# Six graph layers over 50000 nodes: mean aggregation, GRU and convolutions

A Trainium2 kernel in raw Bass, and a series of changes to it. Each change is traced through the code, then its result is given.

The kernel runs six phases, L0 to CV3; each first sums neighbour rows into an HBM table with indirect DMAs and then makes a dense pass over 98 blocks of 512 rows. In the dense pass SP loads and stores blocks, PE transposes and multiplies, ACT evaluates activations and squares, DVE does norms and residuals, and Pool computes powers, operands and seeds. Blocks live in rooms of one SBUF `arena`, grouped into rings of R = 6 or S = 3 rooms and indexed by `k.slot` or `k.s3`. Every stage has a semaphore that rises by one per block, and `after` waits for a block's count. `steps` skews the pipeline: in step k each call works on a block a fixed number of places behind k, or one ahead for SP's `load`.

## The inputs

The reference program's inputs, by name, type and shape:

~~~text
x: float32 [50000, 128]
src: int32 [62500]
dst: int32 [62500]
L0_gnn_Wl: float32 [128, 128]
L0_gnn_bl: float32 [128]
L0_gnn_Wr: float32 [128, 128]
L0_gnn_br: float32 [128]
L1_gnn_W_msg: float32 [128, 128]
L1_gnn_b_msg: float32 [128]
L1_gnn_w_ih: float32 [384, 128]
L1_gnn_w_hh: float32 [384, 128]
L1_gnn_b_ih: float32 [384]
L1_gnn_b_hh: float32 [384]
L1_gnn_ln_gamma: float32 [128]
L1_gnn_ln_beta: float32 [128]
L2_gnn_w_self: float32 [128, 128]
L2_gnn_b_self: float32 [128]
L2_gnn_w_neigh: float32 [128, 128]
L2_gnn_b_neigh: float32 [128]
L3_gnn_W1: float32 [128, 128]
L3_gnn_b1: float32 [128]
L3_gnn_W2: float32 [128, 128]
L3_gnn_b2: float32 [128]
L3_gnn_W3: float32 [128, 128]
L3_gnn_b3: float32 [128]
~~~

## The kernel

This version passes the check below. Parts that the changes do not touch are left out, as marked.

~~~python
from contextlib import ExitStack
import concourse.bass as bass
from concourse import mybir
ALU = mybir.AluOpType
ACT = mybir.ActivationFunctionType
AX = mybir.AxisListType
F32 = mybir.dt.float32
F16 = mybir.dt.float16
BF16 = mybir.dt.bfloat16
I32 = mybir.dt.int32
P = 128
D = 128
N = 50000
E = 62500
A = 4
BLK = P * A
NB = -(-N // BLK)
LAST = N - BLK
SHIFT = ((NB - 1) * BLK - LAST) // A
COLS = NB * A
R = 6
S = 3
EP = 125
EJ = E // EP
C = 4
G2 = 2 * C
PR = 8
MAXR = -(-EJ // (2 * PR))
KP = MAXR * 2 * PR
MAXT = -(-E // (P * G2))
KC = MAXT * G2
TRASH = N
ZROWS = 6
ROWS = 396 * P
BIG = float(1 << 24)
FILL = -2.0 * BIG
HOT = 5
HJ = 25
L0, L1, L2, CV1, CV2, CV3 = range(6)
PHASES = 6
LN_EPS = 1e-5
NORM_EPS = {L0: 1e-6, CV1: 1e-8, CV2: 1e-8}
STAGES = {
# ... lines 44 to 86 left out
def base(stage, ph):
    return NB * sum(q < ph for q in STAGES[stage])
STORES = {L0: 2, L1: 2, L2: 2, CV1: 3, CV2: 2, CV3: 1}
NORMED = (L0, L1, L2, CV3)
FINAL = {L0: 6, L1: 9, L2: 5, CV1: 5, CV2: 5, CV3: 5}
DEPTH = 3
def stores_before(ph, slot):
    return 16 * sum(STORES[q] for q in range(ph)) * len(range(slot, NB, R))
def build(nc, x, src, dst, Wl, bl, Wr, br, W_msg, b_msg, w_ih, w_hh, b_ih, b_hh, gamma, beta,
          w_self, b_self, w_neigh, b_neigh, W1, b1, W2, b2, W3, b3, out):
    with ExitStack() as ctx:
        def sb(name, shape, dt=F32):
            return ctx.enter_context(nc.sbuf_tensor(name, shape, dt))
        def sem(name):
            return ctx.enter_context(nc.semaphore(name))
        def table(name, rows):
            return nc.dram_tensor(name, [rows, D], F32, kind="Internal").ap()
        x1, x2, y3, h1, y4, y5 = (table(n, N) for n in ("x1", "x2", "y3", "h1", "y4", "y5"))
        sums = [table("sum_even", ROWS), table("sum_odd", ROWS)]
        lists = nc.dram_tensor("lists", [P * KC + P * KP, 2], I32, kind="Internal").ap()
        OWN = [x, x1, x2, y3, h1, y3]
        SOURCE = [x, x1, x2, y3, y4, y5]
        RESULT = [x1, x2, y3, y4, y5, out]
# ... lines 110 to 125 left out
        BIAS = {L0: bl_, L2: bself_, CV1: bc1_, CV2: bc2_, CV3: bc3_}
# ... lines 127 to 135 left out
        SCALE = {L0: inv_s, L2: inv_d, CV1: dis, CV2: dis, CV3: dis}
        SEED = {L0: own_n, L1: own_n, L2: own_n1, CV1: own_n1, CV2: own_n1}
# ... lines 138 to 142 left out
        before = sb("before", [P, P])
        ROOMS = 3 * R + 13 * S
        arena = sb("arena", [P, ROOMS, BLK])
        at = [0]
        def ring(n):
            at[0] += n
            return arena[:, at[0] - n:at[0], :]
        own, own_T, extra = ring(R), ring(R), ring(R)
        sm, scaled, gT = ring(S), ring(S), ring(S)
        u, r, res = ring(S), ring(S), ring(S)
        result, seed, update = ring(S), ring(S), ring(S)
        new, kept, state, cand = ring(S), ring(S), ring(S), ring(S)
        at[0] = 0
        def prep(k):
            at[0] += 1
            assert at[0] <= ROOMS
            return arena[:, at[0] - 1, 0:k]
        def prep2(k):
            at[0] += 2
            assert at[0] <= ROOMS
            return arena[:, at[0] - 2:at[0], :].rearrange("p a k -> p (a k)")[:, 0:k]
        raw = arena[:, ROOMS - 3:ROOMS, :].rearrange("p a k -> p (a k)")[:, 0:9 * D].rearrange("p (i d) -> p i d", d=D)
        src_i, dst_i = prep(EJ).bitcast(I32), prep(EJ).bitcast(I32)
        src_f, dst_f, differ, place_f = prep(EJ), prep(EJ), prep(EJ), prep(EJ)
# ... lines 167 to 215 left out
        bank = [ctx.enter_context(nc.psum_tensor(f"bank{i}", [P, BLK], F32)) for i in range(8)]
# ... lines 217 to 233 left out
            def __init__(self, b, slot, turn):
                self.b, self.slot, self.turn = b, slot % R, turn
                self.s3 = self.slot % S
                self.two = self.slot % 2
            def back(self, n):
                return Blk(self.b - n, self.slot - n, self.turn + (self.slot - n) // R)
            def exists(self):
                return not isinstance(self.b, int) or 0 <= self.b < NB
            def last(self):
                return isinstance(self.b, int) and self.b == NB - 1
        landed = [[sem(f"landed{ph}_{g}") for g in range(2)] for ph in range(PHASES)]
        def after(eng, name, ph, k):
            if k.exists():
                eng.wait_ge(stage[name], k.b + (base(name, ph) + 1))
        def after_stores(eng, ph, k):
            if k.exists():
                eng.wait_ge(stored[k.slot], (k.turn + 1) * (16 * STORES[ph]) + stores_before(ph, k.slot))
        def after_loads(eng, ph, k):
            eng.wait_ge(loaded[k.slot], (k.turn + 1) * 32 + 32 * ph * len(range(k.slot, NB, R)))
        def alone(eng):
            eng.sem_inc(s_alone, 1)
        def rows_of(t, k):
            first = LAST if k.last() else k.b * BLK
            return t[bass.ds(first, BLK), :].rearrange("(p a) d -> p (a d)", a=A)
        def col(t, k, a):
            return t[:, bass.ds(k.b * A + a, 1)]
        def cols(t, k):
            return t[:, bass.ds(k.b * A, A)].unsqueeze(2).to_broadcast([P, A, D])
        def each(i):
            return rows_bc[:, i, :].unsqueeze(1).to_broadcast([P, A, D])
        def sub(t, a):
            return t[:, a * D:(a + 1) * D]
        def v3(t):
            return t.rearrange("p (a d) -> p a d", a=A)
        def product_bank(ph, k):
            return bank[4 + (k.s3 if ph in (CV1, CV2) else k.two)]
        def steps(eng, body, depth):
            first = -(-(depth + S) // R)
            whole = (NB - 2) // R
            for n in range(first * R):
                body(Blk(n, n, n // R))
            with eng.Fori(first, whole) as q:
                for slot in range(R):
                    body(Blk(q * R + slot, slot, q))
            for n in range(whole * R, NB + depth):
                body(Blk(n, n, n // R))
        block = ctx.enter_context(nc.Block())
        @block.sync
        def _(sp):
# ... lines 283 to 312 left out
            def load(ph, k):
                for name in {L0: ("residual",), L1: ("turned", "own_message"), L2: ("turned", "own_ready"),
                             CV1: ("own_ready",), CV2: ("residual",), CV3: ("own_ready",)}[ph]:
                    after(sp, name, ph, k.back(R))
                    alone(sp)
                sp.dma_start(own[:, k.slot, :], rows_of(OWN[ph], k)).then_inc(loaded[k.slot], 16)
                after(sp, "turned" if ph == L1 else "prescaled", ph, k.back(S))
                alone(sp)
                sp.dma_start(sm[:, k.s3, :], rows_of(sums[ph % 2], k)).then_inc(loaded[k.slot], 16)
            def store_h1(k):
                after(sp, "residual", CV1, k)
                alone(sp)
                sp.dma_start(rows_of(h1, k), res[:, k.s3, :]).then_inc(stored[k.slot], 16)
            def store_result(ph, k):
                if k.last():
                    after_stores(sp, ph, k.back(1))
                    if ph == CV1:
                        store_h1(k)
                after(sp, "result", ph, k)
                alone(sp)
                sp.dma_start(rows_of(RESULT[ph], k), result[:, k.s3, :]).then_inc(stored[k.slot], 16)
            def store_seed(ph, k):
                after(sp, "seeded", ph, k)
                alone(sp)
                sp.dma_start(rows_of(sums[(ph + 1) % 2], k), seed[:, k.s3, :]).then_inc(stored[k.slot], 16)
            def dense(ph):
                sp.wait_ge(s_pass_done, ph + 1)
                if ph == L0:
                    sp.wait_ge(s_roots, 1)
                load(ph, Blk(0, 0, 0))
                def step(k):
                    if not isinstance(k.b, int) or k.b + 1 < NB:
                        load(ph, k.back(-1))
                    if ph in SEED and k.back(FINAL[ph] + 2).exists():
                        store_seed(ph, k.back(FINAL[ph] + 2))
                    if k.back(FINAL[ph] + 1).exists():
                        store_result(ph, k.back(FINAL[ph] + 1))
                    if ph == CV1 and k.back(FINAL[ph]).exists() and not k.back(FINAL[ph]).last():
                        store_h1(k.back(FINAL[ph]))
                steps(sp, step, FINAL[ph] + DEPTH)
            for ph in range(PHASES):
                dense(ph)
            for slot in range(R):
                sp.wait_ge(stored[slot], stores_before(PHASES, slot))
        @block.gpsimd
        def _(pool):
# ... lines 359 to 391 left out
            def deal(q, g, first=False):
# ... lines 393 to 400 left out
                for j in range(PR):
                    pool.indirect_dma_start(lists, bass.IndirectOffsetOnAxis(ap=deal_now[:, g, j:j + 1], axis=0),
                                            pairs_now[:, g, j, :], None).then_inc(s_dealt[g], 16)
            deal(0, 0, first=True)
            deal(0, 1, first=True)
# ... lines 406 to 422 left out
            def add(ph, q, g, first=False):
# ... lines 424 to 431 left out
                for c in range(C):
                    pool.indirect_dma_start(sums[ph % 2], bass.IndirectOffsetOnAxis(ap=to_now[:, room, c:c + 1], axis=0),
                                            rows_sum[:, room, c, :], None, compute_op=ALU.add).then_inc(added[ph], 16)
            def aggregate(ph):
                if ph == L0:
                    pool.wait_ge(s_zeroed, 32)
                else:
                    for slot in range(R):
                        pool.wait_ge(stored[slot], stores_before(ph, slot))
                gather(ph, 0, 0)
                gather(ph, 0, 1)
# ... lines 443 to 451 left out
                pool.memset(pass_mark[:, :], 0.0).then_inc(s_pass_done, 1)
            def power(ph, k, out_, in_, i, needs, gives):
                after(pool, needs, ph, k)
                pool.tensor_tensor(out_[:, k.slot, :], in_[:, k.slot, :], powers[:, i, :], ALU.pow).then_inc(stage[gives], 1)
            def prescale(k):
                after(pool, "own_added", L0, k)
                after(pool, "turned", L0, k.back(S))
                pool.tensor_tensor(v3(scaled[:, k.s3, :]), v3(sm[:, k.s3, :]), cols(SCALE[L0], k),
                                   ALU.mult).then_inc(stage["prescaled"], 1)
            def operand(ph, k):
                after_loads(pool, ph, k)
                after(pool, "residual", ph, k.back(R))
                if ph == L2:
                    pool.tensor_tensor(v3(extra[:, k.slot, :]), v3(own[:, k.slot, :]), each(BIAS[L2]),
                                       ALU.add).then_inc(stage["own_ready"], 1)
                    return
                pool.tensor_tensor(v3(extra[:, k.slot, :]), v3(own[:, k.slot, :]), cols(dis_inv, k),
                                   ALU.mult).then_inc(stage["own_ready"], 1)
            def seeds(ph, k):
                after(pool, "result", ph, k)
                after_stores(pool, ph, k.back(S))
                pool.tensor_tensor(v3(seed[:, k.s3, :]), v3(result[:, k.s3, :]), cols(SEED[ph], k),
                                   ALU.mult).then_inc(stage["seeded"], 1)
            def dense(ph):
                def step(k):
                    j = k.back(FINAL[ph] - 1)
                    if ph in NORMED and j.exists():
                        power(ph, j, rs, ve, 0, "var_eps", "rstd")
                    if k.exists():
                        if ph == L0:
                            prescale(k)
                        if ph in (L2, CV1, CV3):
                            operand(ph, k)
                    if ph == L0 and k.back(3).exists():
                        power(ph, k.back(3), nrm, ss, 1, "squared", "norm")
                    if ph in SEED and k.back(FINAL[ph] + 1).exists():
                        seeds(ph, k.back(FINAL[ph] + 1))
                    if ph in (CV1, CV2) and k.back(3).exists():
                        power(ph, k.back(3), nrm, ss, 1, "squared", "norm")
                steps(pool, step, FINAL[ph] + DEPTH)
            def dense_gru(k):
                if k.back(7).exists():
                    power(L1, k.back(7), rs_1, ve_1, 0, "var_eps1", "rstd1")
                j = k.back(3)
                if j.exists():
                    after_loads(pool, L1, j)
                    after(pool, "message", L1, j)
                    after(pool, "residual", L1, j.back(R))
                    pool.tensor_tensor(extra[:, j.slot, :], own[:, j.slot, :], scaled[:, j.s3, :],
                                       ALU.add).then_inc(stage["own_message"], 1)
                    after(pool, "own_message", L1, j)
                    pool.tensor_tensor(v3(extra[:, j.slot, :]), v3(extra[:, j.slot, :]), each(beta_),
                                       ALU.add).then_inc(stage["own_ready"], 1)
                j = k.back(4)
                if j.exists():
                    after(pool, "candidate", L1, j)
                    after(pool, "update", L1, j)
                    after(pool, "turned_out", L1, j)
                    after(pool, "state_turned", L1, j.back(S))
                    pool.tensor_tensor(kept[:, j.s3, :], own_T[:, j.slot, :], new[:, j.s3, :],
                                       ALU.subtract).then_inc(stage["old_less_new"], 1)
                    after(pool, "old_less_new", L1, j)
                    pool.tensor_tensor(kept[:, j.s3, :], kept[:, j.s3, :], update[:, j.s3, :],
                                       ALU.mult).then_inc(stage["kept"], 1)
                if k.back(8).exists():
                    power(L1, k.back(8), rs, ve, 0, "var_eps", "rstd")
# ... lines 518 to 526 left out
        def _(pe):
            pe.wait_ge(s_const, 1)
            pe.wait_ge(s_row_n, 1)
            nc.tensor.transpose(bank[3][0:1, 0:P], row_n[:, :], ident[:, :]).then_inc(s_row_turned, 1)
            nc.tensor.matmul(bank[7][:, 0:1], before[:, :], row_n[:, :], start=True, stop=True, skip_group_check=True)
            nc.tensor.matmul(bank[7][:, 1:2], ones[:, :], row_n[:, :], start=True, stop=True,
# ... lines 533 to 537 left out
            def own_hist(j, slot, first=False):
                pe.wait_ge(s_own_hot, j + 1)
                nc.tensor.matmul(bank[3][:, 0:COLS], hot_lane[:, slot, :], hot_col[:, slot, :], start=first, stop=True,
                                 skip_group_check=True).then_inc(s_own_hist, 1)
# ... lines 542 to 547 left out
            def key_hist(c, slot, first=False):
                pe.wait_ge(s_key_hot, c + 1)
                for d in range(2):
                    last = nc.tensor.matmul(bank[4 + d][:, 0:COLS], hot_lane[:, 2 * slot + d, :], hot_col[:, 2 * slot + d, :],
                                            start=first, stop=True, skip_group_check=True)
                last.then_inc(s_key_hist, 1)
# ... lines 554 to 563 left out
            def sum_equal(ph, q, g, first=False):
                room = g % 2
                pe.wait_ge(matched[ph], q * 2 + (g + 1))
                pe.wait_ge(landed[ph][room], q * (16 * C) + (16 * C if g >= 0 else 0))
                if not first:
                    pe.wait_ge(rows_out[ph], q * 2 + (g - 1))
# ... lines 570 to 574 left out
            def count_keys(ph, q, g, first=False):
                if ph == L0:
                    for c in range(C):
                        key_hist(q * G2 + (g * C + c), c % 2, first=first and c == 0)
# ... lines 579 to 607 left out
            def multiply(ph, k):
                after(pe, "turned_out", ph, k)
                if ph == L0:
                    after(pe, "relued", ph, k.back(2))
                else:
                    after(pe, "residual", ph, k.back(3 if ph in (CV1, CV2) else 2))
                into = product_bank(ph, k)
                w_sum = {L0: straight[:, 1, :], L2: weights_T[:, 8, :], CV1: straight[:, 2, :], CV2: straight[:, 3, :],
                         CV3: straight[:, 4, :]}[ph]
                w_own = {L0: straight[:, 0, :], L2: weights_T[:, 7, :]}.get(ph)
                for a in range(A):
                    if ph != L2:
                        nc.tensor.matmul(sub(into, a), ident[:, :], rows_bc[:, BIAS[ph], :], start=True, stop=False)
                    if w_own is not None:
                        nc.tensor.matmul(sub(into, a), sub(own_T[:, k.slot, :], a), w_own, start=ph == L2, stop=False)
                    last = nc.tensor.matmul(sub(into, a), sub(gT[:, k.s3, :], a), w_sum, start=False, stop=True)
                last.then_inc(stage["product"], 1)
            def column_sums(k):
                after(pe, "result", L0, k)
                w = inv_n[:, 1:2] if k.last() else inv_n[:, 0:1]
                for a in range(A):
                    last = nc.tensor.matmul(bank[6][:, 0:1], sub(result[:, k.s3, :], a), w,
                                            start=isinstance(k.b, int) and k.b == 0 and a == 0, stop=True,
                                            skip_group_check=True)
                last.then_inc(stage["summed"], 1)
            def dense(ph):
                def step(k):
                    if k.back(1).exists():
                        turn(ph, k.back(1))
                    if k.back(2).exists():
                        multiply(ph, k.back(2))
                    if ph == L0 and k.back(6).exists():
                        column_sums(k.back(6))
                steps(pe, step, FINAL[ph] + DEPTH)
            def dense_gru(k):
                if k.exists():
                    after_loads(pe, L1, k)
                    after(pe, "turned_out", L1, k.back(1))
                    for a in range(A):
                        nc.tensor.transpose(sub(bank[0], a), sub(own[:, k.slot, :], a), ident[:, :])
                        last = nc.tensor.transpose(sub(bank[1], a), sub(sm[:, k.s3, :], a), ident[:, :])
                    last.then_inc(stage["turned"], 1)
                j = k.back(6)
                if j.exists():
                    after(pe, "state", L1, j)
                    after(pe, "state_out", L1, j.back(1))
                    ahead = j.back(-3)
                    after(pe, "msg_out", L1, ahead if ahead.exists() else Blk(NB - 1, NB - 1, (NB - 1) // R))
                    for a in range(A):
                        last = nc.tensor.transpose(sub(bank[3], a), sub(kept[:, j.s3, :], a), ident[:, :])
                    last.then_inc(stage["state_turned"], 1)
                j = k.back(1)
                if j.exists():
                    after(pe, "turned_out", L1, j)
                    after(pe, "message", L1, j.back(1))
                    for a in range(A):
                        last = nc.tensor.matmul(sub(bank[2], a), sub(gT[:, j.s3, :], a), weights_T[:, 0, :],
                                                start=True, stop=True)
                    last.then_inc(stage["product"], 1)
                j = k.back(3)
                if j.exists():
                    after(pe, "msg_out", L1, j)
                    x_T, m_T = own_T[:, j.slot, :], u[:, j.s3, :]
                    after(pe, "reset", L1, j.back(1))
                    nc.tensor.matmul(bank[4][:, :], weights_T[:, 1, :], m_T, start=True, stop=False)
                    nc.tensor.matmul(bank[4][:, :], weights_T[:, 4, :], x_T, start=False, stop=True)
                    after(pe, "reset_hidden", L1, j.back(1))
                    nc.tensor.matmul(bank[5][:, :], weights_T[:, 6, :], x_T, start=True, stop=True
                                     ).then_inc(stage["gates_rh"], 1)
                    after(pe, "candidate_in", L1, j.back(1))
                    nc.tensor.matmul(bank[7][:, :], weights_T[:, 3, :], m_T, start=True, stop=True)
                    after(pe, "update", L1, j.back(1))
                    nc.tensor.matmul(bank[6][:, :], weights_T[:, 2, :], m_T, start=True, stop=False)
                    nc.tensor.matmul(bank[6][:, :], weights_T[:, 5, :], x_T, start=False, stop=True
                                     ).then_inc(stage["gates_zn"], 1)
                j = k.back(2)
                if j.exists():
                    after(pe, "message", L1, j)
                    after(pe, "state_out", L1, j.back(4))
                    for a in range(A):
                        last = nc.tensor.transpose(sub(bank[3], a), sub(scaled[:, j.s3, :], a), ident[:, :])
                    last.then_inc(stage["msg_turned"], 1)
# ... lines 690 to 702 left out
        def _(act):
# ... lines 704 to 710 left out
            def group(ph, q, g, first=False):
                act.wait_ge(summed_eq[ph], q * 2 + (g + 1))
                if not first:
                    act.wait_ge(added[ph], q * (32 * C) + 16 * C * (g - 1))
                nc.scalar.copy(rows_sum[:, g, :, :].rearrange("p c d -> p (c d)"), bank[1 + g][:, :]).then_inc(rows_out[ph], 1)
# ... lines 716 to 721 left out
            def turned_out(ph, k):
                after(act, "turned", ph, k)
                if ph in (L0, L2):
                    after(act, "product", ph, k.back(R))
                    nc.scalar.copy(own_T[:, k.slot, :], bank[k.two][:, :])
                after(act, "product", ph, k.back(S))
                nc.scalar.copy(gT[:, k.s3, :], bank[2 + k.two][:, :]).then_inc(stage["turned_out"], 1)
            def prescale(ph, k):
                after_loads(act, ph, k)
                after(act, "turned", ph, k.back(S))
                for a in range(A):
                    last = nc.scalar.activation(sub(scaled[:, k.s3, :], a), sub(sm[:, k.s3, :], a), ACT.Copy,
                                                scale=col(SCALE[ph], k, a))
                last.then_inc(stage["prescaled"], 1)
            def squares(ph, k):
                after(act, "product", ph, k)
                rows = product_bank(ph, k)
                if ph == L0:
                    after(act, "residual", ph, k.back(S))
                    nc.scalar.activation(r[:, k.s3, :], rows[:, :], ACT.Relu).then_inc(stage["relued"], 1)
                    after(act, "relued", ph, k)
                    rows = r[:, k.s3, :]
                for a in range(A):
                    last = nc.scalar.activation(junk_sq[:, k.s3, a, :], sub(rows, a), ACT.Square,
                                                accum_out=ss[:, k.slot, a:a + 1])
                last.then_inc(stage["squared"], 1)
            def gelu(ph, k):
                after(act, "residual", ph, k)
                after(act, "result", ph, k.back(S))
                nc.scalar.activation(r[:, k.s3, :], res[:, k.s3, :], ACT.Gelu).then_inc(stage["gelued"], 1)
            def dense(ph):
                def step(k):
                    if ph == L0 and k.back(3).exists():
                        squares(ph, k.back(3))
                    if k.back(1).exists():
                        turned_out(ph, k.back(1))
                    if ph in (CV1, CV2) and k.back(3).exists():
                        squares(ph, k.back(3))
                    if ph in (CV1, CV2) and k.back(4).exists():
                        gelu(ph, k.back(4))
                    if ph in (L2, CV3) and k.exists():
                        prescale(ph, k)
                if ph in (CV1, CV2):
                    nc.scalar.preload_act_table(ACT.Gelu)
                steps(act, step, FINAL[ph] + DEPTH)
            def dense_gru(k):
                if k.exists():
                    after(act, "turned", L1, k)
                    after(act, "gates_zn", L1, k.back(R))
                    after(act, "old_less_new", L1, k.back(R))
                    nc.scalar.copy(own_T[:, k.slot, :], bank[0][:, :])
                    after(act, "product", L1, k.back(S))
                    nc.scalar.copy(gT[:, k.s3, :], bank[1][:, :]).then_inc(stage["turned_out"], 1)
                j = k.back(6)
                if j.exists():
                    after(act, "state_turned", L1, j)
                    after(act, "stats1", L1, j.back(S))
                    after(act, "normed1", L1, j.back(S))
                    nc.scalar.copy(state[:, j.s3, :], bank[3][:, :]).then_inc(stage["state_out"], 1)
                j = k.back(4)
                if j.exists():
                    after(act, "candidate_in", L1, j)
                    after(act, "state", L1, j.back(S))
                    nc.scalar.activation(new[:, j.s3, :], cand[:, j.s3, :], ACT.Tanh, bias=gate_c[:, 2:3]
                                         ).then_inc(stage["candidate"], 1)
                j = k.back(7)
                if j.exists():
                    after(act, "shifted1", L1, j)
                    after(act, "state_out", L1, j)
                    after(act, "result", L1, j.back(S))
                    for a in range(A):
                        last = nc.scalar.activation(sub(res[:, j.s3, :], a), sub(state[:, j.s3, :], a), ACT.Identity,
                                                    bias=nb_1[:, j.slot, a:a + 1], scale=rs_1[:, j.slot, a:a + 1])
                    last.then_inc(stage["normed1"], 1)
                j = k.back(FINAL[L1] + 1)
                if j.exists():
                    after(act, "result", L1, j)
                    after_stores(act, L1, j.back(S))
                    for a in range(A):
                        last = nc.scalar.activation(sub(seed[:, j.s3, :], a), sub(result[:, j.s3, :], a), ACT.Copy,
                                                    scale=col(SEED[L1], j, a))
                    last.then_inc(stage["seeded"], 1)
                j = k.back(3)
                if j.exists():
                    after(act, "gates_rh", L1, j)
                    after(act, "reset_hidden", L1, j.back(S))
                    nc.scalar.activation(r[:, j.s3, :], bank[4][:, :], ACT.Sigmoid, bias=gate_c[:, 0:1]
                                         ).then_inc(stage["reset"], 1)
                    after(act, "gates_zn", L1, j)
                    after(act, "kept", L1, j.back(S))
                    nc.scalar.activation(update[:, j.s3, :], bank[6][:, :], ACT.Sigmoid, bias=gate_c[:, 1:2]
                                         ).then_inc(stage["update"], 1)
                j = k.back(2)
                if j.exists():
                    after(act, "msg_turned", L1, j)
                    after(act, "gates_zn", L1, j.back(S))
                    nc.scalar.copy(u[:, j.s3, :], bank[3][:, :]).then_inc(stage["msg_out"], 1)
# ... lines 819 to 831 left out
        def _(dve):
            done = [0]
            def link(ins):
                done[0] += 1
                ins.then_inc(s_dve, 1)
                dve.wait_ge(s_dve, done[0])
            V = nc.vector
# ... lines 839 to 859 left out
            link(V.tensor_scalar(trips[:, 1:2], trips[:, 4:5], (P * G2).bit_length() - 1, None, ALU.logical_shift_right))
            V.tensor_scalar(trips[:, 2:3], trips[:, 1:2], -1.0, None, ALU.add).then_inc(s_trips, 1)
            dve.wait_ge(s_const, 1)
            link(V.tensor_copy(rank, place_i))
# ... lines 864 to 960 left out
            def count_keys(ph, q, g, first=False):
                if ph == L0:
                    for c in range(C):
                        key_hot(q * G2 + (g * C + c), c % 2, first=first and c < 2)
            def numbers():
# ... lines 966 to 976 left out
                link(V.tensor_scalar(deg_gcn[:, :], deg_d[:, :], 1.0, None, ALU.add))
                V.tensor_scalar(inv_s[:, :], deg_s[:, :], 1.0, None, ALU.max).then_inc(s_nodes, 1)
                link(V.tensor_scalar(inv_d[:, :], deg_d[:, :], 1.0, None, ALU.max))
                V.reciprocal(inv_s[:, :], inv_s[:, :])
# ... lines 981 to 985 left out
                link(V.tensor_scalar(dis_inv[:, :], dis_inv[:, :], 0.5, None, ALU.mult))
                V.reciprocal(dis[:, :], dis_inv[:, :]).then_inc(s_roots, 1)
            def stage_in(ph, q, g, first=False):
                key = 0 if ph == L0 else 1
# ... lines 990 to 994 left out
            def match(ph, q, g, first=False):
# ... lines 996 to 1010 left out
                dve.wait_ge(picked[ph], q * 8 + (4 * g + 1))
                V.tensor_scalar(pick[:, room, 1, :], n_earlier[:, room, :], 1.0, None, ALU.min).then_inc(picked[ph], 1)
                dve.wait_ge(picked[ph], q * 8 + (4 * g + 2))
                V.tensor_tensor(pick[:, room, 2, :], pick[:, room, 0, :], pick[:, room, 1, :], ALU.mult).then_inc(picked[ph], 1)
                dve.wait_ge(picked[ph], q * 8 + (4 * g + 3))
                V.tensor_tensor(pick[:, room, 0, :], pick[:, room, 2, :], key_now[:, room, :], ALU.add).then_inc(picked[ph], 1)
# ... lines 1017 to 1020 left out
            def aggregate(ph):
# ... lines 1022 to 1040 left out
                if ph == L0:
                    numbers()
            def row_stats(ph, k, rows, bn6, tag=""):
                for a in range(A):
                    last = V.bn_stats(bn6[:, k.slot, a, :], sub(rows, a))
                last.then_inc(stage["stats" + tag], 1)
            def mean_variance(ph, k, bn6, mv, tag=""):
                after(dve, "stats" + tag, ph, k)
                alone(dve)
                for a in range(A):
                    last = V.bn_aggr(mv[:, k.slot, a, :], bn6[:, k.slot, a, :])
                last.then_inc(stage["aggr" + tag], 1)
            def variance_eps(ph, k, mv, ve, tag=""):
                after(dve, "aggr" + tag, ph, k)
                V.tensor_scalar(ve[:, k.slot, :], mv[:, k.slot, :, 1], LN_EPS, None, ALU.add).then_inc(stage["var_eps" + tag], 1)
            def shift(ph, k, mv, rs, nb, tag=""):
                V.scalar_tensor_tensor(out=nb[:, k.slot, :], in0=mv[:, k.slot, :, 0], scalar=-1.0, in1=rs[:, k.slot, :],
                                       op0=ALU.mult, op1=ALU.mult).then_inc(stage["shifted" + tag], 1)
            def norm_eps(ph, k):
                after(dve, "norm", ph, k)
                V.tensor_scalar(nrm_e[:, k.slot, :], nrm[:, k.slot, :], NORM_EPS[ph], None, ALU.add).then_inc(stage["norm_eps"], 1)
            def norm_inv(ph, k):
                after(dve, "norm_eps", ph, k)
                V.reciprocal(nrm_inv[:, k.slot, :], nrm_e[:, k.slot, :]).then_inc(stage["norm_inv"], 1)
            def residual_scaled(ph, k):
                x_ = extra[:, k.slot, :] if ph == CV1 else own[:, k.slot, :]
                after(dve, "norm_inv", ph, k)
                if ph == L0:
                    after(dve, "squared", ph, k)
                    rows = r[:, k.s3, :]
                else:
                    after(dve, "product", ph, k)
                    after(dve, "gelued", ph, k.back(S))
                    rows = product_bank(ph, k)
                if ph == CV1:
                    after(dve, "own_ready", ph, k)
                    after_stores(dve, ph, k.back(S))
                for a in range(A):
                    last = V.scalar_tensor_tensor(out=sub(res[:, k.s3, :], a), in0=sub(rows, a),
                                                  scalar=nrm_inv[:, k.slot, a:a + 1], in1=sub(x_, a),
                                                  op0=ALU.mult, op1=ALU.add)
                last.then_inc(stage["residual"], 1)
            def residual(ph, k):
                after(dve, "result", ph, k.back(S))
                after(dve, "product", ph, k)
                after(dve, "own_ready", ph, k)
                V.tensor_tensor(res[:, k.s3, :], product_bank(ph, k)[:, :], extra[:, k.slot, :],
                                ALU.add).then_inc(stage["residual"], 1)
            def finish(ph, k):
                if ph in NORMED:
                    after(dve, "shifted", ph, k)
                else:
                    after(dve, "gelued", ph, k)
                if ph in SEED:
                    after(dve, "seeded", ph, k.back(S))
                if ph == L0:
                    after(dve, "summed", ph, k.back(S))
                after_stores(dve, ph, k.back(S))
                rs_ = (rsd if ph == L2 else rs)[:, k.slot, :]
                for a in range(A):
                    if ph in NORMED:
                        last = V.tensor_scalar(sub(result[:, k.s3, :], a), sub(res[:, k.s3, :], a), rs_[:, a:a + 1],
                                               nb[:, k.slot, a:a + 1], ALU.mult, ALU.add)
                    else:
                        last = V.tensor_scalar(sub(result[:, k.s3, :], a), sub(r[:, k.s3, :], a), col(dis, k, a), None, ALU.mult)
                last.then_inc(stage["result"], 1)
            def own_added(k):
                after_loads(dve, L0, k)
                for a in range(A):
                    last = V.scalar_tensor_tensor(out=sub(sm[:, k.s3, :], a), in0=sub(own[:, k.slot, :], a),
                                                  scalar=col(own_n, k, a), in1=sub(sm[:, k.s3, :], a),
                                                  op0=ALU.mult, op1=ALU.add)
                last.then_inc(stage["own_added"], 1)
            def prescale(ph, k):
                after_loads(dve, ph, k)
                after(dve, "turned", ph, k.back(S))
                for a in range(A):
                    last = V.tensor_scalar(sub(scaled[:, k.s3, :], a), sub(sm[:, k.s3, :], a), col(dis, k, a), None, ALU.mult)
                last.then_inc(stage["prescaled"], 1)
            def dense_normed(ph):
                end = FINAL[ph]
                def step(k):
                    early, late, j = k.back(end - 2), k.back(end - 1), k.back(end)
                    if ph == L0:
                        if early.exists():
                            norm_eps(ph, early)
                        if late.exists():
                            mean_variance(ph, late, bn6, mv)
                        if early.exists():
                            norm_inv(ph, early)
                        if j.exists():
                            after(dve, "rstd", ph, j)
                            shift(ph, j, mv, rs, nb)
                        if late.exists():
                            variance_eps(ph, late, mv, ve)
                        if k.exists():
                            own_added(k)
                        if early.exists():
                            residual_scaled(ph, early)
                    else:
                        if early.exists():
                            residual(ph, early)
                        if late.exists():
                            mean_variance(ph, late, bn6, mv)
                        if j.exists():
                            after(dve, "rstd", ph, j)
                            if ph == L2:
                                V.tensor_tensor(rsd[:, j.slot, :], rs[:, j.slot, :], dis[:, bass.ds(j.b * A, A)],
                                                ALU.mult).then_inc(stage["rstd_dis"], 1)
                            else:
                                shift(ph, j, mv, rs, nb)
                        if late.exists():
                            variance_eps(ph, late, mv, ve)
                        if ph == L2 and j.exists():
                            after(dve, "rstd_dis", ph, j)
                            shift(ph, j, mv, rsd, nb)
                    if j.exists():
                        finish(ph, j)
                    if early.exists():
                        after(dve, "residual", ph, early)
                        row_stats(ph, early, res[:, early.s3, :], bn6)
                steps(dve, step, end + DEPTH)
            def dense_gelu(ph):
                def step(k):
                    if k.back(4).exists():
                        norm_eps(ph, k.back(4))
                    if k.exists():
                        prescale(ph, k)
                    if k.back(4).exists():
                        norm_inv(ph, k.back(4))
                    if k.back(5).exists():
                        finish(ph, k.back(5))
                    if k.back(4).exists():
                        residual_scaled(ph, k.back(4))
                steps(dve, step, FINAL[ph] + DEPTH)
            def dense_gru(k):
                hidden, inner, outer, end = k.back(4), k.back(7), k.back(8), k.back(9)
                if hidden.exists():
                    j = hidden
# ... lines 1180 to 1182 left out
                    V.scalar_tensor_tensor(out=cand[:, j.s3, :], in0=bank[5][:, :], scalar=gate_b[:, 1, 2:3],
                                           in1=r[:, j.s3, :], op0=ALU.add, op1=ALU.mult).then_inc(stage["reset_hidden"], 1)
                if inner.exists():
                    mean_variance(L1, inner, bn6_1, mv_1, "1")
# ... lines 1187 to 1193 left out
                if outer.exists():
                    j = outer
                    after(dve, "normed1", L1, j)
                    V.tensor_tensor(v3(res[:, j.s3, :]), v3(res[:, j.s3, :]), each(gamma_), ALU.mult).then_inc(stage["scaled1"], 1)
                j = k.back(1)
                if j.exists():
# ... lines 1200 to 1206 left out
                if outer.exists():
                    j = outer
                    after(dve, "scaled1", L1, j)
                    after(dve, "own_ready", L1, j)
                    V.tensor_tensor(res[:, j.s3, :], res[:, j.s3, :], extra[:, j.slot, :], ALU.add).then_inc(stage["residual"], 1)
                if end.exists():
                    after(dve, "rstd", L1, end)
# ... lines 1214 to 1235 left out
            for ph in range(PHASES):
                if ph == L1:
                    dve.wait_ge(stage["summed"], NB)
                    V.tensor_copy(mean_col[:, :], bank[6][:, 0:1]).then_inc(s_mean, 1)
                aggregate(ph)
# ... lines 1241 to 1249 left out
_INS = ['x', 'src', 'dst', 'L0_gnn_Wl', 'L0_gnn_bl', 'L0_gnn_Wr', 'L0_gnn_br', 'L1_gnn_W_msg', 'L1_gnn_b_msg',
# ... lines 1251 to 1253 left out
def kernel(**inputs):
# ... lines 1255 to 1260 left out
    for name in _INS:
        a = _np.ascontiguousarray(inputs[name])
        arrays[f"in_{name}_dram"] = a
        args.append(nc.dram_tensor(f"in_{name}_dram", a.shape, _mybir.dt.from_np(a.dtype), kind="ExternalInput").ap())
    args.append(nc.dram_tensor("out_0_dram", (N, D), _mybir.dt.float32, kind="ExternalOutput").ap())
# ... lines 1266 to 1269 left out
~~~

## The check

Each version is built for the chip and then run in the instruction-level simulator with its race detector on. The run must end, and the outputs must be finite and agree with the reference within bounds. A version can fail by a data race (a PSUM bank conflict among them), a semaphore race, a deadlock, NaN or inf, wrong values, a read of memory that it has not written, or a refusal by the build. The simulator fills memory that was never written with NaN and refuses most reads of bytes that still belong to an earlier tile.

## Change 1, to the kernel above

~~~diff
--- before.py
+++ after.py
@@ -482,12 +482,10 @@
                             prescale(k)
                         if ph in (L2, CV1, CV3):
                             operand(ph, k)
-                    if ph == L0 and k.back(3).exists():
+                    if ph in NORM_EPS and k.back(3).exists():
                         power(ph, k.back(3), nrm, ss, 1, "squared", "norm")
                     if ph in SEED and k.back(FINAL[ph] + 1).exists():
                         seeds(ph, k.back(FINAL[ph] + 1))
-                    if ph in (CV1, CV2) and k.back(3).exists():
-                        power(ph, k.back(3), nrm, ss, 1, "squared", "norm")
                 steps(pool, step, FINAL[ph] + DEPTH)
             def dense_gru(k):
                 if k.back(7).exists():
@@ -751,12 +749,10 @@
                 nc.scalar.activation(r[:, k.s3, :], res[:, k.s3, :], ACT.Gelu).then_inc(stage["gelued"], 1)
             def dense(ph):
                 def step(k):
-                    if ph == L0 and k.back(3).exists():
+                    if ph in NORM_EPS and k.back(3).exists():
                         squares(ph, k.back(3))
                     if k.back(1).exists():
                         turned_out(ph, k.back(1))
-                    if ph in (CV1, CV2) and k.back(3).exists():
-                        squares(ph, k.back(3))
                     if ph in (CV1, CV2) and k.back(4).exists():
                         gelu(ph, k.back(4))
                     if ph in (L2, CV3) and k.exists():
@@ -1081,7 +1077,6 @@
                                                   op0=ALU.mult, op1=ALU.add)
                 last.then_inc(stage["residual"], 1)
             def residual(ph, k):
-                after(dve, "result", ph, k.back(S))
                 after(dve, "product", ph, k)
                 after(dve, "own_ready", ph, k)
                 V.tensor_tensor(res[:, k.s3, :], product_bank(ph, k)[:, :], extra[:, k.slot, :],
~~~

The change issues `squares` and `power` for CV1 and CV2 at the earlier place already used for L0, and drops the `result` wait at the head of `residual`. Two things are to be checked: whether `finish` has read `res[:, k.s3, :]` for the block three earlier before `residual` overwrites it, and whether the waits of `squares`, `power` and `seeds` form no cycle in CV1 and CV2.

In L2 `FINAL` is 5, so step k of `dense_normed` opens with `residual` for block k-3 and runs `finish` for block k-5 near its end. `finish` of block 0 is issued in step 5, with only `row_stats` of block 2 behind it. Step 6 then opens with `residual` of block 3, and both blocks use `res[:, 0, :]`. The waits ahead of that write are `residual` of block 2, issued before the `finish`, and `product` and `own_ready` of block 3. `multiply` of block 3 asks for `residual` of block 1; `operand` asks for its load. None covers `result` of block 0, so the overwrite is unordered against the read.

On a chip four `bn_stats` lie between them in VectorE's strict FIFO; the check's race rule is what breaks.

In CV1 and CV2 `squares` of block k-3 waits for `product`, which needs `turned_out` of block k-3 from ACT's step k-2 and `residual` of block k-6. `power` needs that `squared`, and `seeds` serves `finish` three blocks later. No cycle forms, but L2 comes first and races.

Verdict: it fails with a data race.

Result: the version failed with a data race.

~~~text
RaceCondition: Single-core race (core 0)
WRITE(arena) without proper synchronization with prior op READ(arena) which is DVE instruction #8391, but this WRITE is only synchronized with DVE instructions through #8390.
Prior Instruction I-17223 : DVE TensorScalarPtr wait:S[shifted]>=197 out=[dt.float32@arena_set+18432:[[29184, 128], [1, 128]]] in=[dt.float32@arena_set+16896:[[29184, 128], [1, 128]], dt.float32@rsd_set:[[24, 128], [1, 1]], dt.float32@nb_set:[[24, 128], [1, 1]]] op0=AluOpType.mult reverse0=False op1=AluOpType.add reverse1=False apply_transpose=False is_tensor_scalar_addr=False is_scalar_tensor_tensor=False is_tensor_tensor_scan=False negate_second_output=False 
[cut]
~~~

## Change 2, to the kernel above

~~~diff
--- before.py
+++ after.py
@@ -149,9 +149,12 @@
             return arena[:, at[0] - n:at[0], :]
         own, own_T, extra = ring(R), ring(R), ring(R)
         sm, scaled, gT = ring(S), ring(S), ring(S)
-        u, r, res = ring(S), ring(S), ring(S)
+        r, u, res = ring(S), ring(S), ring(S)
         result, seed, update = ring(S), ring(S), ring(S)
         new, kept, state, cand = ring(S), ring(S), ring(S), ring(S)
+        first_u, first_new = 3 * R + 4 * S, 3 * R + 9 * S
+        res_long = arena[:, first_u:first_u + R, :]
+        result_long, seed_long = arena[:, first_new:first_new + R, :], arena[:, first_new + R:first_new + 2 * R, :]
         at[0] = 0
         def prep(k):
             at[0] += 1
@@ -265,6 +268,14 @@
             return t[:, a * D:(a + 1) * D]
         def v3(t):
             return t.rearrange("p (a d) -> p a d", a=A)
+        def span(ph):
+            return S if ph == L1 else R
+        def res_of(ph, k):
+            return res[:, k.s3, :] if ph == L1 else res_long[:, k.slot, :]
+        def result_of(ph, k):
+            return result[:, k.s3, :] if ph == L1 else result_long[:, k.slot, :]
+        def seed_of(ph, k):
+            return seed[:, k.s3, :] if ph == L1 else seed_long[:, k.slot, :]
         def product_bank(ph, k):
             return bank[4 + (k.s3 if ph in (CV1, CV2) else k.two)]
         def steps(eng, body, depth):
@@ -334,7 +345,7 @@
             def store_seed(ph, k):
                 after(sp, "seeded", ph, k)
                 alone(sp)
-                sp.dma_start(rows_of(sums[(ph + 1) % 2], k), seed[:, k.s3, :]).then_inc(stored[k.slot], 16)
+                sp.dma_start(rows_of(sums[(ph + 1) % 2], k), seed_of(ph, k)).then_inc(stored[k.slot], 16)
             def dense(ph):
                 sp.wait_ge(s_pass_done, ph + 1)
                 if ph == L0:
@@ -469,8 +480,8 @@
                                    ALU.mult).then_inc(stage["own_ready"], 1)
             def seeds(ph, k):
                 after(pool, "result", ph, k)
-                after_stores(pool, ph, k.back(S))
-                pool.tensor_tensor(v3(seed[:, k.s3, :]), v3(result[:, k.s3, :]), cols(SEED[ph], k),
+                after_stores(pool, ph, k.back(span(ph)))
+                pool.tensor_tensor(v3(seed_of(ph, k)), v3(result_of(ph, k)), cols(SEED[ph], k),
                                    ALU.mult).then_inc(stage["seeded"], 1)
             def dense(ph):
                 def step(k):
@@ -626,7 +637,7 @@
                 after(pe, "result", L0, k)
                 w = inv_n[:, 1:2] if k.last() else inv_n[:, 0:1]
                 for a in range(A):
-                    last = nc.tensor.matmul(bank[6][:, 0:1], sub(result[:, k.s3, :], a), w,
+                    last = nc.tensor.matmul(bank[6][:, 0:1], sub(result_of(L0, k), a), w,
                                             start=isinstance(k.b, int) and k.b == 0 and a == 0, stop=True,
                                             skip_group_check=True)
                 last.then_inc(stage["summed"], 1)
@@ -748,7 +759,7 @@
             def gelu(ph, k):
                 after(act, "residual", ph, k)
                 after(act, "result", ph, k.back(S))
-                nc.scalar.activation(r[:, k.s3, :], res[:, k.s3, :], ACT.Gelu).then_inc(stage["gelued"], 1)
+                nc.scalar.activation(r[:, k.s3, :], res_of(ph, k), ACT.Gelu).then_inc(stage["gelued"], 1)
             def dense(ph):
                 def step(k):
                     if ph == L0 and k.back(3).exists():
@@ -1070,21 +1081,21 @@
                     rows = r[:, k.s3, :]
                 else:
                     after(dve, "product", ph, k)
-                    after(dve, "gelued", ph, k.back(S))
+                    after(dve, "gelued", ph, k.back(R))
                     rows = product_bank(ph, k)
                 if ph == CV1:
                     after(dve, "own_ready", ph, k)
-                    after_stores(dve, ph, k.back(S))
+                    after_stores(dve, ph, k.back(R))
                 for a in range(A):
-                    last = V.scalar_tensor_tensor(out=sub(res[:, k.s3, :], a), in0=sub(rows, a),
+                    last = V.scalar_tensor_tensor(out=sub(res_of(ph, k), a), in0=sub(rows, a),
                                                   scalar=nrm_inv[:, k.slot, a:a + 1], in1=sub(x_, a),
                                                   op0=ALU.mult, op1=ALU.add)
                 last.then_inc(stage["residual"], 1)
             def residual(ph, k):
-                after(dve, "result", ph, k.back(S))
+                after(dve, "result", ph, k.back(R))
                 after(dve, "product", ph, k)
                 after(dve, "own_ready", ph, k)
-                V.tensor_tensor(res[:, k.s3, :], product_bank(ph, k)[:, :], extra[:, k.slot, :],
+                V.tensor_tensor(res_of(ph, k), product_bank(ph, k)[:, :], extra[:, k.slot, :],
                                 ALU.add).then_inc(stage["residual"], 1)
             def finish(ph, k):
                 if ph in NORMED:
@@ -1092,17 +1103,17 @@
                 else:
                     after(dve, "gelued", ph, k)
                 if ph in SEED:
-                    after(dve, "seeded", ph, k.back(S))
+                    after(dve, "seeded", ph, k.back(span(ph)))
                 if ph == L0:
-                    after(dve, "summed", ph, k.back(S))
-                after_stores(dve, ph, k.back(S))
+                    after(dve, "summed", ph, k.back(R))
+                after_stores(dve, ph, k.back(span(ph)))
                 rs_ = (rsd if ph == L2 else rs)[:, k.slot, :]
                 for a in range(A):
                     if ph in NORMED:
-                        last = V.tensor_scalar(sub(result[:, k.s3, :], a), sub(res[:, k.s3, :], a), rs_[:, a:a + 1],
+                        last = V.tensor_scalar(sub(result_of(ph, k), a), sub(res_of(ph, k), a), rs_[:, a:a + 1],
                                                nb[:, k.slot, a:a + 1], ALU.mult, ALU.add)
                     else:
-                        last = V.tensor_scalar(sub(result[:, k.s3, :], a), sub(r[:, k.s3, :], a), col(dis, k, a), None, ALU.mult)
+                        last = V.tensor_scalar(sub(result_of(ph, k), a), sub(r[:, k.s3, :], a), col(dis, k, a), None, ALU.mult)
                 last.then_inc(stage["result"], 1)
             def own_added(k):
                 after_loads(dve, L0, k)
@@ -1158,7 +1169,7 @@
                         finish(ph, j)
                     if early.exists():
                         after(dve, "residual", ph, early)
-                        row_stats(ph, early, res[:, early.s3, :], bn6)
+                        row_stats(ph, early, res_of(ph, early), bn6)
                 steps(dve, step, end + DEPTH)
             def dense_gelu(ph):
                 def step(k):
~~~

The change gives `res`, `result` and `seed` rings of R rooms outside L1, as views over neighbouring arena rooms, and lengthens the matching waits. Two things are to be checked: whether L1's last accesses to `new`, `kept`, `state` and `cand` precede L2's writes to `result_long` and `seed_long`, and whether `store_h1` and `store_result` read the rooms that `residual_scaled` and `finish` write.

`result_long` covers rooms 45 to 50, L1's `new` and `kept`; `seed_long` covers 51 to 56, `state` and `cand`. In L1 the transpose of `kept` raises `state_turned`, `state_out` waits for it, and `normed1` reads `state` behind that; `scaled1` and `residual` follow. Pool opens L2's `aggregate` by waiting for all earlier stores, 16·(2+2)·17 = 1088 on slot 0, and L1's `store_result` waits for `result`. L2's loads wait for `s_pass_done`, so this place holds.

In L0 `finish` writes block 0 to `result_of(ph, k)`, which is room 45. SP's `store_result` waits for that `result` and then sends `result[:, k.s3, :]`, room 36, in a line the diff left alone. L0's `finish` never writes rooms 36 to 38. They hold only what preparation left, and a view such as `prep(EJ)` fills 500 of a room's 512 columns, while the store reads all 512.

`store_h1` has the same fault: for block 0 it sends room 33 while `residual_scaled` writes room 30. That is in CV1, three phases later. The L0 store is met first and reads memory never written.

Verdict: it reads memory that it has not written, or goes out of bounds.

Result: the version read memory that it had not written, or went out of bounds.

~~~text
RuntimeError: Attempt to read data for sbuf tensor arena (id: 36) accessed memory that's partially uninitialized
~~~

## Change 3, to the kernel above

~~~diff
--- before.py
+++ after.py
@@ -482,12 +482,10 @@
                             prescale(k)
                         if ph in (L2, CV1, CV3):
                             operand(ph, k)
-                    if ph == L0 and k.back(3).exists():
+                    if ph in NORM_EPS and k.back(3).exists():
                         power(ph, k.back(3), nrm, ss, 1, "squared", "norm")
                     if ph in SEED and k.back(FINAL[ph] + 1).exists():
                         seeds(ph, k.back(FINAL[ph] + 1))
-                    if ph in (CV1, CV2) and k.back(3).exists():
-                        power(ph, k.back(3), nrm, ss, 1, "squared", "norm")
                 steps(pool, step, FINAL[ph] + DEPTH)
             def dense_gru(k):
                 if k.back(7).exists():
@@ -751,12 +749,10 @@
                 nc.scalar.activation(r[:, k.s3, :], res[:, k.s3, :], ACT.Gelu).then_inc(stage["gelued"], 1)
             def dense(ph):
                 def step(k):
-                    if ph == L0 and k.back(3).exists():
+                    if ph in NORM_EPS and k.back(3).exists():
                         squares(ph, k.back(3))
                     if k.back(1).exists():
                         turned_out(ph, k.back(1))
-                    if ph in (CV1, CV2) and k.back(3).exists():
-                        squares(ph, k.back(3))
                     if ph in (CV1, CV2) and k.back(4).exists():
                         gelu(ph, k.back(4))
                     if ph in (L2, CV3) and k.exists():
@@ -1081,7 +1077,6 @@
                                                   op0=ALU.mult, op1=ALU.add)
                 last.then_inc(stage["residual"], 1)
             def residual(ph, k):
-                after(dve, "result", ph, k.back(S))
                 after(dve, "product", ph, k)
                 after(dve, "own_ready", ph, k)
                 V.tensor_tensor(res[:, k.s3, :], product_bank(ph, k)[:, :], extra[:, k.slot, :],
@@ -1120,45 +1115,37 @@
             def dense_normed(ph):
                 end = FINAL[ph]
                 def step(k):
-                    early, late, j = k.back(end - 2), k.back(end - 1), k.back(end)
-                    if ph == L0:
-                        if early.exists():
-                            norm_eps(ph, early)
-                        if late.exists():
-                            mean_variance(ph, late, bn6, mv)
-                        if early.exists():
-                            norm_inv(ph, early)
-                        if j.exists():
-                            after(dve, "rstd", ph, j)
+                    if ph == L0 and k.back(end - 2).exists():
+                        norm_eps(ph, k.back(end - 2))
+                    if k.back(end - 1).exists():
+                        mean_variance(ph, k.back(end - 1), bn6, mv)
+                    if ph == L0 and k.back(end - 2).exists():
+                        norm_inv(ph, k.back(end - 2))
+                    j = k.back(end)
+                    if j.exists():
+                        after(dve, "rstd", ph, j)
+                        if ph == L2:
+                            V.tensor_tensor(rsd[:, j.slot, :], rs[:, j.slot, :], dis[:, bass.ds(j.b * A, A)],
+                                            ALU.mult).then_inc(stage["rstd_dis"], 1)
+                        else:
                             shift(ph, j, mv, rs, nb)
-                        if late.exists():
-                            variance_eps(ph, late, mv, ve)
-                        if k.exists():
-                            own_added(k)
-                        if early.exists():
-                            residual_scaled(ph, early)
-                    else:
-                        if early.exists():
-                            residual(ph, early)
-                        if late.exists():
-                            mean_variance(ph, late, bn6, mv)
-                        if j.exists():
-                            after(dve, "rstd", ph, j)
-                            if ph == L2:
-                                V.tensor_tensor(rsd[:, j.slot, :], rs[:, j.slot, :], dis[:, bass.ds(j.b * A, A)],
-                                                ALU.mult).then_inc(stage["rstd_dis"], 1)
-                            else:
-                                shift(ph, j, mv, rs, nb)
-                        if late.exists():
-                            variance_eps(ph, late, mv, ve)
-                        if ph == L2 and j.exists():
-                            after(dve, "rstd_dis", ph, j)
-                            shift(ph, j, mv, rsd, nb)
+                    if k.back(end - 1).exists():
+                        variance_eps(ph, k.back(end - 1), mv, ve)
+                    if ph == L0 and k.exists():
+                        own_added(k)
+                    if ph == L2 and j.exists():
+                        after(dve, "rstd_dis", ph, j)
+                        shift(ph, j, mv, rsd, nb)
+                    if k.back(end - 2).exists():
+                        if ph == L0:
+                            residual_scaled(ph, k.back(end - 2))
+                        else:
+                            residual(ph, k.back(end - 2))
                     if j.exists():
                         finish(ph, j)
-                    if early.exists():
-                        after(dve, "residual", ph, early)
-                        row_stats(ph, early, res[:, early.s3, :], bn6)
+                    if k.back(end - 2).exists():
+                        after(dve, "residual", ph, k.back(end - 2))
+                        row_stats(ph, k.back(end - 2), res[:, k.back(end - 2).s3, :], bn6)
                 steps(dve, step, end + DEPTH)
             def dense_gelu(ph):
                 def step(k):
~~~

The change moves `squares` and `power` for CV1 and CV2 earlier, drops the `result` wait from `residual`, and gives `dense_normed` one step order with `residual` after `variance_eps`. Two things are to be checked: whether `finish` has read `res[:, k.s3, :]` for the block three earlier before `residual` overwrites it, and whether every wait in the new orders is met by work that can already be issued.

In L2 and CV3 `FINAL` is 5, and step k of `dense_normed` now runs `mean_variance` for block k-4, then `variance_eps`, then `residual` for block k-3. The previous reader of that room is `finish` of block k-6, issued in step k-1 with `row_stats` of block k-4 behind it. `mean_variance` waits for `stats` of block k-4, raised by the last of those `bn_stats`. The Trainium skill's page "PSUM — Partial Sum Buffer" calls VectorE's queue strict FIFO, so that count covers the `finish` too. Block 0 is read before block 3 overwrites `res[:, 0, :]`.

`rstd` of block k-5 comes from Pool's step k-1, fed by `variance_eps` in DVE's step k-1. `product` of block k-3 asks for `residual` of block k-5, from step k-2. In CV1 and CV2 `squares` of block k-3 needs `product`, hence `turned_out` of block k-3 from ACT's step k-2 and `residual` of block k-6 from DVE's step k-2. `power` needs that `squared`; `seeds` behind it serves `finish` of block k-3, in step k+2. Every wait points back to work already issuable.

Verdict: it passes the check.

Result: the version passed the check.

## Change 4, to the kernel above

~~~diff
--- before.py
+++ after.py
@@ -486,8 +486,6 @@
                         power(ph, k.back(3), nrm, ss, 1, "squared", "norm")
                     if ph in SEED and k.back(FINAL[ph] + 1).exists():
                         seeds(ph, k.back(FINAL[ph] + 1))
-                    if ph in (CV1, CV2) and k.back(3).exists():
-                        power(ph, k.back(3), nrm, ss, 1, "squared", "norm")
                 steps(pool, step, FINAL[ph] + DEPTH)
             def dense_gru(k):
                 if k.back(7).exists():
@@ -751,12 +749,10 @@
                 nc.scalar.activation(r[:, k.s3, :], res[:, k.s3, :], ACT.Gelu).then_inc(stage["gelued"], 1)
             def dense(ph):
                 def step(k):
-                    if ph == L0 and k.back(3).exists():
+                    if ph in NORM_EPS and k.back(3).exists():
                         squares(ph, k.back(3))
                     if k.back(1).exists():
                         turned_out(ph, k.back(1))
-                    if ph in (CV1, CV2) and k.back(3).exists():
-                        squares(ph, k.back(3))
                     if ph in (CV1, CV2) and k.back(4).exists():
                         gelu(ph, k.back(4))
                     if ph in (L2, CV3) and k.exists():
@@ -1081,7 +1077,6 @@
                                                   op0=ALU.mult, op1=ALU.add)
                 last.then_inc(stage["residual"], 1)
             def residual(ph, k):
-                after(dve, "result", ph, k.back(S))
                 after(dve, "product", ph, k)
                 after(dve, "own_ready", ph, k)
                 V.tensor_tensor(res[:, k.s3, :], product_bank(ph, k)[:, :], extra[:, k.slot, :],
~~~

The change removes Pool's `power` call guarded by `ph in (CV1, CV2)`, merges the two `squares` calls under `NORM_EPS`, and drops the `result` wait from `residual`. Two things are to be checked: whether `finish` has read `res[:, k.s3, :]` for the block three earlier before `residual` overwrites it, and whether every `norm` count that `norm_eps` awaits is produced in L0, CV1 and CV2.

The order inside `dense_normed` is untouched: in L2, where `FINAL` is 5, step k starts with `residual` for block k-3 and reaches `finish` for block k-5 later. Step 5 issues `finish` of block 0, which reads `res[:, 0, :]`, then `row_stats` of block 2. Step 6 issues `residual` of block 3, which writes the same room. Ahead of the write stand waits on `residual` of block 2, issued before that `finish`, and on `product` and `own_ready` of block 3, which rest on `residual` of block 1 and on loads. Nothing on the way implies `result` of block 0, so read and write race. VectorE's strict FIFO would keep a chip's reads ahead; the check's rule is broken.

Pool's remaining `power` for `norm` stands under `if ph == L0`, giving 98 increments. `norm_eps` also runs in CV1 and CV2 through `dense_gelu`; with L0's 98 counted by `base`, CV1's block 0 awaits 99, which nobody produces. DVE would stop there for good. That second fault lies in CV1, one phase after L2, so the race is met first.

Verdict: it fails with a data race.

Result: the version failed with a data race.

~~~text
RaceCondition: Single-core race (core 0)
WRITE(arena) without proper synchronization with prior op READ(arena) which is DVE instruction #8391, but this WRITE is only synchronized with DVE instructions through #8390.
Prior Instruction I-17119 : DVE TensorScalarPtr wait:S[shifted]>=197 out=[dt.float32@arena_set+18432:[[29184, 128], [1, 128]]] in=[dt.float32@arena_set+16896:[[29184, 128], [1, 128]], dt.float32@rsd_set:[[24, 128], [1, 1]], dt.float32@nb_set:[[24, 128], [1, 1]]] op0=AluOpType.mult reverse0=False op1=AluOpType.add reverse1=False apply_transpose=False is_tensor_scalar_addr=False is_scalar_tensor_tensor=False is_tensor_tensor_scan=False negate_second_output=False 
[cut]
~~~

## Change 5, on top of change 3

~~~diff
--- before.py
+++ after.py
@@ -1077,6 +1077,7 @@
                                                   op0=ALU.mult, op1=ALU.add)
                 last.then_inc(stage["residual"], 1)
             def residual(ph, k):
+                after(dve, "result", ph, k.back(S))
                 after(dve, "product", ph, k)
                 after(dve, "own_ready", ph, k)
                 V.tensor_tensor(res[:, k.s3, :], product_bank(ph, k)[:, :], extra[:, k.slot, :],
~~~

The change adds to the head of `residual` a wait on `result` for the block S earlier. Two things are to be checked: whether the `finish` that raises `result` to the awaited count is issued before that wait in `dense_normed`, and whether all reads of `res[:, k.s3, :]` by `finish` and `row_stats` for the block S earlier are complete before `residual` writes it.

`residual` is called only from `dense_normed` in L2 and CV3, where `FINAL` is 5. In step k it handles block k-3, so the new wait asks for `result` of block k-6. That `finish` is issued in step k-1, where `j` is block k-6, and its own waits stand ahead of this one on the DVE queue. For blocks 0 to 2 `k.back(S)` does not exist and nothing is awaited. The Fori body starts at step 12, where `residual` takes block 9 and awaits block 6. The count is therefore always raised by an instruction already issued.

`finish` makes four `tensor_scalar` reads of the room, and the last one raises `result`. The Trainium skill's page "PSUM — Partial Sum Buffer" calls VectorE's queue strict FIFO, so the count covers all four. `row_stats` of block k-6 was issued in step k-3, and `mean_variance` waited for its `stats` in step k-2. In step k `mean_variance` also waits for `stats` of block k-4, issued behind that `finish`. Both readers are done before `residual` writes, and the added wait blocks nothing.

Verdict: it passes the check.

Result: the version passed the check.
